# A change to a kernel

A Trainium2 kernel in raw Bass. Each change is traced through the code before it is run; then its result is given, and at the end why.

## The inputs

From the reference program:

~~~python
kernel_name = 'mk_conv_seq_d2_conv_nchw512_579db4'
~~~

The reference program's inputs, by name, type and shape:

~~~text
x: float32 [8, 512, 128, 128]
L0_conv_w_down: float32 [256, 2, 3, 3]
L0_conv_w_conv: float32 [8, 2]
L0_conv_w_up: float32 [512]
L1_conv_w_guide: float32 [128, 512]
L1_conv_w_fuse: float32 [512, 128]
L1_conv_bn_gamma: float32 [512]
L1_conv_bn_beta: float32 [512]
L1_conv_bn_mean: float32 [512]
L1_conv_bn_var: float32 [512]
~~~

## The kernel

This version passes the check below. Parts that the changes do not touch are left out, as marked.

~~~python
from contextlib import ExitStack
import concourse.bass as bass
import numpy as np
from concourse import mybir
F32 = mybir.dt.float32
BF16 = mybir.dt.bfloat16
ALU = mybir.AluOpType
ACT = mybir.ActivationFunctionType
AX = mybir.AxisListType
ds = bass.ds
P = 128
B, CH, H, W = 8, 512, 128, 128
HC, WC = H // 2, W // 2
PX = HC * WC
TILES = CH // 2 // P
XR = 16
CR = XR // 2
S = H // XR
U = S // 2
STEPS = TILES * S
CN = CR * WC
K, N = 8, 2
KM_ITERS, EM_ITERS = 10, 10
EPS, BN_EPS = 1e-6, 1e-5
CHUNKS = PX // P
BLK = 512
FEAT = 2 * K + 1
TAPS = [(i, ky, kx) for ky in (1, 2) for kx in (1, 0, 2) for i in range(2)] + \
    [(i, 0, kx) for kx in (0, 1, 2) for i in range(2)]
MAX_PE_TAPS = 14
def pe_taps(j, phase):
    return 9 if isinstance(j, int) and j == 0 else {"start": 12, "iterate": 14, "finish": 11}[phase]
def dve_taps(j, phase):
    return sorted(TAPS[pe_taps(j, phase):], key=lambda tap: tap[2] == 0)
C_ID, C_U, C_COEF, C_FIRST, C_LAST = 0, 128, 256, 384, 512
C_SEED, C_TRI, C_IOTA, C_PREF = 640, 656, 720, 728
C_ALL = 736
UP = (2 * HC) / (HC - 0.5)
PS_CONV, PS_T, PS_UP, PS_SMALL = 0, 1, 3, 7
SM_SUM, SM_Y1, SM_Y2 = 256, 320, 328
def shape_constants():
    def coords(n_in, n_out):
        at = np.linspace(0.0, n_in - 1.0, n_out).astype(np.float32)
        low = np.floor(at).astype(np.int64)
        return low, np.minimum(low + 1, n_in - 1), (at - low.astype(np.float32)).astype(np.float32)
# ... lines 46 to 70 left out
def build(nc, x, w_down, w_conv, w_up, w_guide, w_fuse, bn, consts, out):
    with ExitStack() as ctx:
        def sb(name, shape, dt=F32):
            return ctx.enter_context(nc.sbuf_tensor(name, shape, dt))
        def sem(name):
            return ctx.enter_context(nc.semaphore(name))
# ... lines 77 to 120 left out
        mu = sb("mu", [P, N, 2 * K])
        mu2 = sb("mu2", [P, N, K])
        varw = sb("varw", [P, N, K + 1])
        logs = sb("logs", [P, N, K + 1])
        ivar = sb("ivar", [P, N, K])
        coef = sb("coef", [P, N, 2 * K])
        cdiff = sb("cdiff", [P, 2 * K])
        lterm = sb("lterm", [P, N, K + 1])
        ldiff = sb("ldiff", [P, K + 1])
        lconst = sb("lconst", [P, 1])
        odds = sb("odds", [P, CHUNKS])
# ... lines 132 to 135 left out
        rn = sb("rn", [P, N])
# ... lines 137 to 147 left out
        ps = ctx.enter_context(nc.psum_tensor("ps", [P, 8, 512], F32))
# ... lines 149 to 168 left out
        up_taken = [sem(f"up_taken{i}") for i in range(2)]
        shifted = [sem(f"shifted{i}") for i in range(2)]
        result = [sem(f"result{i}") for i in range(2)]
        km_x = sem("km_x")
        km_t = [sem(f"km_t{h}") for h in range(2)]
        km_c = [sem(f"km_c{h}") for h in range(2)]
        km_g = sem("km_g")
        km_dve = sem("km_dve")
        km_pe = sem("km_pe")
        km_done = sem("km_done")
        v_ps = sem("v_ps")
        em_stat = sem("em_stat")
        em_stat_ps = sem("em_stat_ps")
        em_var = sem("em_var")
        em_logs = sem("em_logs")
        em_logp = sem("em_logp")
        em_exp = sem("em_exp")
        em_part = sem("em_part")
        em_sum = sem("em_sum")
        fin_dve = sem("fin_dve")
        fin_act = sem("fin_act")
        fin_pe = sem("fin_pe")
        params = sem("params")
        TABLE_DMAS, SETUP_DMAS = 2, 5
        xv = x.rearrange("b (t c i) (s r) w -> b t c i s (r w)", t=TILES, i=2, r=XR)
        ov = out.rearrange("b (t c i) (s r) w -> b t c i s (r w)", t=TILES, i=2, r=XR)
        def dram(view, b, t, s):
            return view[ds(b, 1), t, :, :, ds(s, 1), :].rearrange("a c i s f -> c (a i) (s f)")
        def dram_channel(view, b, t, s, i):
            return view[ds(b, 1), t, :, i, ds(s, 1), :].rearrange("a c s f -> c (a s f)")
        def stages(eng, stage_body):
            stage_body(0, 0, True, False, False)
            stage_body(1, 1, True, True, False)
            with eng.Fori(1, B // 2) as jj:
                for p in range(2):
                    stage_body(2 * jj + p, p, True, True, True)
            stage_body(B, 0, False, True, True)
            stage_body(B + 1, 1, False, False, True)
        def runs(em, eng, body):
            if not em:
                for t in range(TILES):
                    with eng.Fori(0, U) as u:
                        body(t, u, "none", 0)
                return
            body(0, 0, "start", 0)
            with eng.Fori(1, U) as u:
                body(0, u, "iterate", 2 * u - 2)
            with eng.Fori(0, 2) as u:
                body(1, u, "iterate", 2 * u + 2 * (U - 1))
            for u in range(2, U):
                body(1, u, "finish", 0)
        free_from_start = {"tensor": [*tp, *up_ps], "scalar": tc,
                           "vector": [conv_taken, *up_taken]}
        def wait_all(eng, *waits):
            waits = [(s_, v if isinstance(v, int) else eng.snap(v)) for s_, v in waits]
            for s_, v in waits:
                eng.wait_ge(s_, v)
            eng.sem_inc(passed)
        def diagonals(eng, t):
            for n, (i, ky, kx) in enumerate(TAPS[:MAX_PE_TAPS]):
                k = 9 * i + 3 * ky + kx
                if eng is nc.scalar:
                    eng.activation(taps[:, t, n, :], ident, ACT.Copy, scale=wd[:, t, k:k + 1])
                else:
                    eng.tensor_scalar(taps[:, t, n, :], ident, wd[:, t, k:k + 1], None, ALU.mult)
            eng.drain().then_inc(taps_ready, 1)
        block = ctx.enter_context(nc.Block())
        @block.sync
        def _(sp):
            sp.dma_start(cst[:, :], consts).then_inc(tables_in, 16)
            sp.dma_start(wd[:, :, :], w_down).then_inc(tables_in, 16)
            def load(b, t, s, h):
                sp.dma_start(xin[:, h, :, 1:XR + 1, :].rearrange("c i r w -> c i (r w)"),
                             dram(xv, b, t, s)).then_inc(x_in[h], 16)
            def load_again(b, t, s, h, i):
                sp.dma_start(xres[:, h, i, :, :].rearrange("c r w -> c (r w)"),
                             dram_channel(xv, b, t, s, i)).then_inc(xres_in[h][i], 16)
            load(0, 0, 0, 0)
            load(0, 0, 1, 1)
            for tile, src in ((wc[:, :, :].rearrange("c k n -> c (k n)"), w_conv), (wu[:, :, :], w_up),
                              (wg[:, :, :], w_guide), (wf[:, :, :], w_fuse), (bnp[:, :, :], bn)):
                sp.dma_start(tile, src).then_inc(setup_in, 16)
            def stage_body(j, do_conv, do_out, more_conv=True, more_out=True):
                def step(t, u, h, nb, nt, nu):
                    g = STEPS * j + S * t + 2 * u + h
                    o = g - 2 * STEPS
                    if do_conv and (nb == 0 or more_conv):
                        wait_all(sp,
                                 (conv_ps, g + 1),
                                 (xsummed, g + 1),
                                 (conv_done, g + 1))
                        wait_all(sp, (halo, g + 2))
                        load(j + nb, nt, 2 * nu + h, h)
                    if do_out:
                        for i in range(2):
                            sp.wait_ge(result[i], o + 1)
                            sp.dma_start(dram_channel(ov, j - 2, t, 2 * u + h, i),
                                         xres[:, h, i, :, :].rearrange("c r w -> c (r w)")) \
                                .then_inc(stored[h][i], 16)
                        if nb == 0 or more_out:
                            for i in range(2):
                                wait_all(sp, (stored[h][i],
                                              16 * (STEPS // 2 * (j - 2) + U * t + u + 1)))
                                load_again(j - 2 + nb, nt, 2 * nu + h, h, i)
                for t in range(TILES):
                    with sp.Fori(0, U - 1) as u:
                        for h in range(2):
                            step(t, u, h, 0, t, u + 1)
                    for h in range(2):
                        step(t, U - 1, h, *((0, t + 1, 0) if t + 1 < TILES else (1, 0, 0)))
            stage_body(0, True, False)
            stage_body(1, True, False)
            sp.wait_ge(km_done, 1)
            for h in range(2):
                for i in range(2):
                    load_again(0, 0, h, h, i)
            with sp.Fori(1, B // 2 - 1) as jj:
                for p in range(2):
                    stage_body(2 * jj + p, True, True)
            stage_body(B - 2, True, True)
            stage_body(B - 1, True, True, more_conv=False)
            stage_body(B, False, True)
            stage_body(B + 1, False, True, more_out=False)
            for h in range(2):
                for i in range(2):
                    sp.wait_ge(stored[h][i], 16 * B * STEPS // 2)
        @block.gpsimd
        def _(pool):
            pool.memset(ones[:, :], 1.0)
            pool.memset(feat[:, :, 2 * K], 1.0)
            pool.memset(stage[:, CR, :], 0.0)
            for p in range(2):
                pool.memset(conv[:, p, TILES * PX:], 0.0)
            pool.drain()
            pool.wait_ge(tables_in, 16 * TABLE_DMAS)
            diagonals(pool, 0)
            def halo_row(g, h, prev_count):
                wait_all(pool,
                         (conv_done, g - 1),
                         (x_in[1 - h], prev_count))
                pool.tensor_copy(xin[:, h, :, 0, :], xin[:, 1 - h, :, XR, :]).then_inc(halo, 1)
            def halo_zero(g):
                if not (isinstance(g, int) and g == 0):
                    wait_all(pool,
                             (conv_done, g - 1))
                pool.memset(xin[:, 0, :, 0, :], 0.0).then_inc(halo, 1)
            def stage_body(j, p, do_conv, do_em, do_out):
                def halos(t, u, top):
                    g = STEPS * j + S * t + 2 * u
                    landed = 8 * (STEPS * j + S * t) + 16 * u
                    if top:
                        halo_zero(g)
                    else:
                        halo_row(g, 0, landed)
                    halo_row(g + 1, 1, landed + 16)
                def rows(t, u, h):
                    o = STEPS * (j - 2) + S * t + 2 * u + h
                    wait_all(pool,
                             (tp[2], o + 1))
                    pool.tensor_copy(stage[:, 0, :], stage[:, CR, :])
                    pool.drain()
                    pool.tensor_copy(stage[:, 1:, :],
                                     conv[:, p, ds(t * PX + CN * (2 * u + h), CN + WC)]
                                     .rearrange("c (r w) -> c r w", w=WC)).then_inc(staged, 1)
                def weights(t, u, h):
                    o = STEPS * (j - 2) + S * t + 2 * u + h
                    pool.wait_ge(up_ps[1], o + 1)
                    pool.tensor_tensor(
                        interp[:, :, :],
                        cst[:, ds(C_COEF + XR * (2 * u + h), XR)].unsqueeze(2).to_broadcast([P, XR, W]),
                        cst[:, C_U:C_U + W].unsqueeze(1).to_broadcast([P, XR, W]),
                        ALU.mult).then_inc(interp_ready, 1)
                def round_(t, u, top):
                    if not do_out:
                        halos(t, u, top)
                        return
                    rows(t, u, 0)
                    if do_conv:
                        g = STEPS * j + S * t + 2 * u
                        landed = 8 * (STEPS * j + S * t) + 16 * u
                        if top:
                            halo_zero(g)
                        else:
                            halo_row(g, 0, landed)
                    weights(t, u, 0)
                    rows(t, u, 1)
                    if do_conv:
                        halo_row(g + 1, 1, landed + 16)
                    weights(t, u, 1)
                if do_out:
                    pool.wait_ge(conv_done, STEPS * (j - 1))
                for t in range(TILES):
                    round_(t, 0, True)
                    with pool.Fori(1, U) as u:
                        round_(t, u, False)
            stage_body(0, 0, True, False, False)
            stage_body(1, 1, True, True, False)
            pool.wait_ge(km_done, 1)
            with pool.Fori(1, B // 2) as jj:
                for p in range(2):
                    stage_body(2 * jj + p, p, True, True, True)
            stage_body(B, 0, False, True, True)
            stage_body(B + 1, 1, False, False, True)
        @block.scalar
        def _(act):
            for free in free_from_start["scalar"]:
                act.sem_inc(free)
            act.wait_ge(tables_in, 16 * TABLE_DMAS)
            diagonals(act, 1)
            def k_means():
                def copy_round(q):
                    for h in range(2):
                        act.wait_ge(km_t[h], q + 1)
                        if not (isinstance(q, int) and q == 0):
                            act.wait_ge(km_g, q)
                        act.activation(xnormT[:, h, :], ps[:, PS_T + h, 0:TILES * P], ACT.Copy) \
                            .then_inc(km_c[h], 1)
                copy_round(0)
                with act.Fori(1, CHUNKS // 2) as q:
                    copy_round(q)
            def stage_body(j, p, do_conv, do_em, do_out):
                def step(t, u, h, phase, em):
                    g = STEPS * j + S * t + 2 * u + h
                    o = g - 2 * STEPS
                    if do_out:
                        act.wait_ge(up_ps[1], o + 1)
                        act.wait_ge(tp[0], o + 2)
                        act.activation(pairs[:, CR, :], ps[:, PS_CONV, 0:P], ACT.Copy).then_inc(tc[0], 1)
                        for i in range(2):
                            act.wait_ge(tp[1 + i], o + 2)
                            act.activation(pairs[:, 4 * i:4 * i + 4, :].rearrange("c r w -> c (r w)"),
                                           ps[:, PS_T + i, :], ACT.Copy).then_inc(tc[1 + i], 1)
                    if phase == "iterate":
                        e = EM_ITERS * (j - 1) + em + h
                        act.wait_ge(em_var, (EM_ITERS + 1) * (j - 1) + em + h + 1)
                        act.activation(logs[:, :, :], varw[:, :, :], ACT.Ln).then_inc(em_logs, 1)
                        act.wait_ge(em_logp, e + 1)
                        for n in range(N):
                            r = act.activation(resp[:, n, :], logp[:, n, :], ACT.Exp,
                                               scale=-1.0 if n == 0 else 1.0)
                        r.then_inc(em_exp, 1)
                    if phase == "finish" and (u, h) == (2, 0):
                        act.wait_ge(fin_dve, 3 * (j - 1) + 1)
                        act.activation(small[:, 3, :], small[:, 2, :], ACT.Exp, scale=-1.0) \
                            .then_inc(fin_act, 1)
                    if do_out:
                        for i in range(2):
                            act.wait_ge(xres_in[h][i], 8 * (STEPS * (j - 2) + S * t) + 16 * u + 16)
                            c = xres[:, h, i, :, :].rearrange("c r w -> c (r w)")
                            act.activation(c, c, ACT.Identity, bias=shift[:, p, 2 * t + i:2 * t + i + 1]) \
                                .then_inc(shifted[i], 1)
                    if do_conv:
                        act.wait_ge(x_in[h], 8 * (STEPS * j + S * t) + 16 * u + 16)
                        for i in range(2):
                            act.activation(junk[:, :], xin[:, h, i, 1:, :].rearrange("c r w -> c (r w)"),
                                           ACT.Copy, accum_out=xsum[:, p, t, i, ds(2 * u + h, 1)])
                            d = act.drain()
                        d.then_inc(xsummed, 1)
                    if do_em and t == 0:
                        if phase == "start" and h == 0:
                            act.wait_ge(conv_done, STEPS * j)
                        for tile in range(TILES):
                            act.activation(junk[:, 0:CN],
                                           conv[:, 1 - p, ds(tile * PX + CN * (2 * u + h), CN)],
                                           ACT.Copy, accum_out=csum[:, tile, ds(2 * u + h, 1)])
                            act.drain()
                def round_(t, u, phase, em):
                    for h in range(2):
                        step(t, u, h, phase, em)
                if do_out:
                    act.wait_ge(params, j - 1)
                runs(do_em, act, round_)
# ... lines 441 to 452 left out
        def _(pe):
# ... lines 454 to 456 left out
            def k_means():
# ... lines 458 to 474 left out
                gram_round(CHUNKS // 2 - 1, False, True)
                def over_channels(col, weights, values, n):
                    pe.wait_ge(km_dve, n + 1)
                    for t in range(TILES):
                        m = pe.matmul(ps[:, PS_SMALL, col:col + K], weights(t), values[:, t, :],
                                      start=t == 0, stop=t == TILES - 1)
                    return m
# ... lines 482 to 499 left out
                pe.matmul(ps[:, PS_SMALL, 4 * K:5 * K], ones[0:K, :], kvd[:, :], start=True, stop=True) \
                    .then_inc(km_pe, 1)
                pe.wait_ge(km_done, 1)
            def means(p, blocks):
                per = CN // P
                for c in range(per * blocks[0], per * blocks[1]):
                    for t in range(TILES):
                        m = pe.matmul(ps[:, PS_SMALL, c * K:(c + 1) * K],
                                      conv[:, p, t * PX + c * P:t * PX + (c + 1) * P],
                                      mean_w[:, t, :], start=t == 0, stop=t == TILES - 1)
                return m
            def next_means(j, p, u, h):
                if (u, h) == (2, 0):
                    pe.wait_ge(fin_dve, 3 * (j - 1) + 1)
                elif (u, h) == (3, 0):
                    pe.wait_ge(fin_dve, 3 * (j - 1) + 3)
                elif (u, h) == (3, 1):
                    pe.wait_ge(params, j)
                blocks = {(2, 0): (0, 2), (2, 1): (2, 4), (3, 0): (4, 6), (3, 1): (6, S - 1)}[u, h]
                pe.wait_ge(conv_done, STEPS * j + S + blocks[1])
                means(p, blocks)
            def mixture_mean(b):
                pe.wait_ge(em_stat, 2 * b + 1)
                pe.matmul(ps[:, PS_SMALL, SM_SUM:SM_SUM + K], ones[:, :], part[:, 0, 0:K],
                          start=True, stop=True).then_inc(em_stat_ps, 1)
            def mixture_start(b):
                pe.wait_ge(em_stat, 2 * b + 2)
                for n, (weights, values) in enumerate((
                        (cst[:, C_FIRST:C_FIRST + P], feat[:, 0, 0:K]),
                        (cst[:, C_LAST:C_LAST + P], feat[:, CHUNKS - 1, 0:K]),
                        (ones[:, :], part[:, 0, 0:K]))):
                    m = pe.matmul(ps[:, PS_SMALL, SM_SUM + n * K:SM_SUM + (n + 1) * K], weights, values,
                                  start=True, stop=True)
                m.then_inc(em_stat_ps, 1)
            def excite_in(b):
                pe.wait_ge(fin_dve, 3 * b + 2)
                for n in range(2 * TILES):
                    m = pe.matmul(ps[:, PS_SMALL, SM_Y1:SM_Y1 + 1], wg[:, n, :],
                                  chmean[:, :, :].rearrange("c t i -> c (t i)")[:, n:n + 1],
                                  start=n == 0, stop=n == 2 * TILES - 1)
                m.then_inc(fin_pe, 1)
            def excite_out(b):
                pe.wait_ge(fin_dve, 3 * b + 3)
                for n in range(2 * TILES):
                    m = pe.matmul(ps[:, PS_SMALL, SM_Y2 + n:SM_Y2 + n + 1], wf[:, n, :],
                                  squeeze[:, :], start=True, stop=True)
                m.then_inc(fin_pe, 1)
            def stage_body(j, p, do_conv, do_em, do_out):
                def step(t, u, h, phase, em):
                    g = STEPS * j + S * t + 2 * u + h
                    o = g - 2 * STEPS
                    if do_out:
                        pe.wait_ge(staged, o + 1)
                        pe.wait_ge(conv_taken, g + 1 if do_conv else B * STEPS + 1)
                        pe.transpose(ps[:, PS_CONV, 0:P],
                                     stage[:, CR:CR + 2, :].rearrange("c r w -> c (r w)"), ident) \
# ... lines 556 to 565 left out
                    if do_conv:
                        pe.wait_ge(x_in[h], 8 * (STEPS * j + S * t) + 16 * u + 16)
                        pe.wait_ge(conv_taken, g + 1)
                        if do_out:
# ... lines 570 to 584 left out
                    if phase == "start":
                        if h == 0:
                            pe.wait_ge(conv_done, STEPS * j)
                            first = 0 if isinstance(j, int) and j == 1 else S - 1
                            means(1 - p, (first, S)).then_inc(v_ps, 1)
# ... lines 590 to 598 left out
                    def mixture_sums():
                        e = EM_ITERS * (j - 1) + em + h
                        pe.wait_ge(em_part, e + 1)
                        pe.matmul(ps[:, PS_SMALL, SM_SUM:SM_SUM + N * FEAT], ones[:, :],
                                  part[:, :, :].rearrange("c n k -> c (n k)"),
                                  start=True, stop=True).then_inc(em_sum, 1)
                    if phase == "iterate" and do_conv:
                        mixture_sums()
# ... lines 607 to 619 left out
                    if phase == "iterate" and not do_conv:
                        mixture_sums()
                def round_(t, u, phase, em):
                    for h in range(2):
                        step(t, u, h, phase, em)
# ... lines 625 to 634 left out
        def _(dve):
            def tt(out_, a, b, op):
                dve.tensor_tensor(out_, a, b, op)
                return dve.drain()
            def tsc(out_, a, s1, s2, op0, op1=ALU.bypass):
                dve.tensor_scalar(out_, a, s1, s2, op0, op1) if s2 is not None else \
                    dve.tensor_scalar(out_, a, s1, None, op0)
                return dve.drain()
            def stt(out_, a, s, b, op0, op1):
                dve.scalar_tensor_tensor(out_, a, s, b, op0, op1)
                return dve.drain()
            def red(out_, a, op=ALU.add):
                dve.tensor_reduce(out_, a, AX.X, op)
                return dve.drain()
            def recip(out_, a):
                dve.reciprocal(out_, a)
                return dve.drain()
# ... lines 652 to 654 left out
            def k_means():
# ... lines 656 to 661 left out
                def normalise(q):
                    for h in range(2):
                        if not (isinstance(q, int) and q == 0):
                            dve.wait_ge(km_t[h], q)
                        for t in range(TILES):
                            m = dve.tensor_scalar(xnorm[:, h, t, :],
                                                  conv[:, 0, ds(t * PX + P * (2 * q + h), P)],
                                                  lo[:, t:t + 1], hi[:, t:t + 1], ALU.subtract, ALU.mult)
                        m.then_inc(km_x, 1)
                normalise(0)
                with dve.Fori(1, CHUNKS // 2) as q:
                    normalise(q)
                dve.wait_ge(km_g, CHUNKS // 2)
                for a in range(TILES):
                    dve.tensor_copy(gram[:, a, :], ps[:, PS_UP + a, 0:TILES * P])
# ... lines 677 to 682 left out
                def wide(v, shape=(P, TILES, K)):
                    return v.unsqueeze(1 if v.shape[1] == K else 2).to_broadcast(list(shape))
# ... lines 685 to 714 left out
                dve.drain()
                tsc(kvd[:, :], ident[0:K, 0:K], kmv[:, 1:2], None, ALU.mult).then_inc(km_dve, 1)
                dve.wait_ge(km_pe, 3 * (KM_ITERS + 1) + PX // BLK + 1)
                dve.tensor_copy(kv[:, :], ps[:, PS_SMALL, 4 * K:5 * K])
                dve.drain()
                other = kv[:, :].unsqueeze(1).to_broadcast([P, K, K])
                own = kv[:, :].unsqueeze(2).to_broadcast([P, K, K])
                tt(klt[:, :, :], other, own, ALU.is_lt)
                tt(keq[:, :, :], other, own, ALU.is_equal)
                tt(keq[:, :, :], keq[:, :, :], cst[:, C_TRI:C_TRI + K * K].rearrange("c (k m) -> c k m", k=K),
                   ALU.mult)
                tt(klt[:, :, :], klt[:, :, :], keq[:, :, :], ALU.add)
                red(rank[:, :], klt[:, :, :])
                tt(kt[:, :, :], member[:, :, :], wide(rank[:, :]), ALU.mult)
                red(kbest[:, :], kt[:, :, :])
                tt(sorted_member[:, :, :], wide(kbest[:, :]), wide(cst[:, C_IOTA:C_IOTA + K]), ALU.is_equal)
                red(kbest[:, :], member_n[:, :, :])
                tt(mean_w[:, :, :], sorted_member[:, :, :], wide(kbest[:, :]), ALU.mult).then_inc(km_done, 1)
            f_ck = feat[:, :, :]
            f_kc = feat[:, :, :].rearrange("p c k -> p k c")
            def mixture_mean():
                got = ps[:, PS_SMALL, 0:CHUNKS * K].rearrange("p (c k) -> p c k", k=K)
                dve.tensor_copy(f_ck[:, :, 0:K], got)
                dve.tensor_reduce(part[:, 0, 0:K], got.rearrange("p c k -> p k c"), AX.X, ALU.add)
                dve.drain().then_inc(em_stat, 1)
            def mixture_variance():
                tsc(dmean[:, :], ps[:, PS_SMALL, SM_SUM:SM_SUM + K], 1.0 / PX, None, ALU.mult)
                d = f_ck[:, :, 0:K]
                tt(d, d, dmean[:, :].unsqueeze(1).to_broadcast([P, CHUNKS, K]), ALU.subtract)
                tt(f_ck[:, :, K:2 * K], d, d, ALU.mult)
                red(part[:, 0, 0:K], f_kc[:, K:2 * K, :]).then_inc(em_stat, 1)
            def mixture_start():
                dve.tensor_copy(mu[:, :, 0:K], ps[:, PS_SMALL, SM_SUM:SM_SUM + N * K]
                                .rearrange("p (n k) -> p n k", n=N))
                for n in range(N):
                    dve.tensor_scalar(varw[:, n, 0:K], ps[:, PS_SMALL, SM_SUM + N * K:SM_SUM + (N + 1) * K],
                                      1.0 / PX, EPS, ALU.mult, ALU.add)
                    dve.memset(varw[:, n, K:K + 1], 1.0 / N)
                dve.drain().then_inc(em_var, 1)
                tt(mu2[:, :, :], mu[:, :, 0:K], mu[:, :, 0:K], ALU.mult)
            def em_expect(e):
                dve.reciprocal(ivar[:, :, :], varw[:, :, 0:K])
                dve.drain()
                dve.tensor_tensor(coef[:, :, 0:K], mu[:, :, 0:K], ivar[:, :, :], ALU.mult)
                dve.tensor_scalar(coef[:, :, K:2 * K], ivar[:, :, :], -0.5, None, ALU.mult)
                dve.tensor_tensor(lterm[:, :, 0:K], mu2[:, :, :], ivar[:, :, :], ALU.mult)
                dve.drain()
                tt(cdiff[:, :], coef[:, 1, :], coef[:, 0, :], ALU.subtract)
                terms = prod[:, 0, :, :].rearrange("p f c -> p (f c)")[:, 0:CHUNKS * 2 * K] \
                    .rearrange("p (c f) -> p c f", f=2 * K)
                dve.tensor_tensor(terms, f_ck[:, :, 0:2 * K],
                                  cdiff[:, :].unsqueeze(1).to_broadcast([P, CHUNKS, 2 * K]), ALU.mult)
                dve.wait_ge(em_logs, e + 1)
                dve.tensor_tensor(lterm[:, :, 0:K], lterm[:, :, 0:K], logs[:, :, 0:K], ALU.add)
                dve.tensor_scalar(lterm[:, :, K], logs[:, :, K], -2.0, float(K * np.log(2 * np.pi)),
                                  ALU.mult, ALU.add)
                dve.drain()
                dve.tensor_reduce(odds[:, :], terms, AX.X, ALU.add)
                dve.tensor_tensor(ldiff[:, :], lterm[:, 0, :], lterm[:, 1, :], ALU.subtract)
                dve.drain()
                red(lconst[:, :], ldiff[:, :])
                tsc(lconst[:, :], lconst[:, :], 0.5, None, ALU.mult)
                dve.tensor_scalar(logp[:, 0, :], odds[:, :], lconst[:, 0:1], 0.0, ALU.add, ALU.max)
                dve.tensor_scalar(logp[:, 1, :], odds[:, :], lconst[:, 0:1], 0.0, ALU.add, ALU.min)
                dve.drain().then_inc(em_logp, 1)
            def em_sums(e):
                dve.wait_ge(em_exp, e + 1)
                tt(esum[:, :], resp[:, 0, :], resp[:, 1, :], ALU.add)
                recip(esum[:, :], esum[:, :])
                tt(resp[:, :, :], resp[:, :, :], esum[:, :].unsqueeze(1).to_broadcast([P, N, CHUNKS]),
                   ALU.mult)
                for n in range(N):
                    dve.tensor_tensor(prod[:, n, :, :], f_kc,
                                      resp[:, n, :].unsqueeze(1).to_broadcast([P, FEAT, CHUNKS]), ALU.mult)
                dve.drain()
                red(part[:, :, :], prod[:, :, :, :]).then_inc(em_part, 1)
            def em_update(e):
                dve.wait_ge(em_sum, e + 1)
                sums = ps[:, PS_SMALL, SM_SUM:SM_SUM + N * FEAT].rearrange("p (n k) -> p n k", n=N)
                dve.tensor_scalar(varw[:, :, K], sums[:, :, 2 * K], 1.0 / PX, None, ALU.mult)
                recip(rn[:, :], sums[:, :, 2 * K])
                tt(mu[:, :, :], sums[:, :, 0:2 * K], rn[:, :].unsqueeze(2).to_broadcast([P, N, 2 * K]),
                   ALU.mult)
                tt(mu2[:, :, :], mu[:, :, 0:K], mu[:, :, 0:K], ALU.mult)
                tt(varw[:, :, 0:K], mu[:, :, K:2 * K], mu2[:, :, :], ALU.subtract)
                tsc(varw[:, :, 0:K], varw[:, :, 0:K], EPS, EPS, ALU.add, ALU.max).then_inc(em_var, 1)
            def conv_edges(q):
                rows = conv[:, q, 0:TILES * PX].rearrange("c (t h w) -> c t h w", t=TILES, w=WC)
                cols = conv[:, q, 0:TILES * PX].rearrange("c (t h w) -> c t w h", t=TILES, w=WC)
                dve.tensor_reduce(cedge[:, 0, :], rows[:, :, 0:HC:HC - 1, :], AX.XY, ALU.add)
                dve.tensor_reduce(cedge[:, 1, :], cols[:, :, 0:WC:WC - 1, :], AX.XY, ALU.add)
                dve.tensor_reduce(cedge[:, 2, :], rows[:, :, 0:HC:HC - 1, 0:WC:WC - 1], AX.XY, ALU.add)
                dve.drain()
                tt(cedge[:, 0, :], cedge[:, 0, :], cedge[:, 1, :], ALU.add)
                stt(cedge[:, 0, :], cedge[:, 2, :], -0.25, cedge[:, 0, :], ALU.mult, ALU.add)
            def order_components():
                le, gt_, z, s0, s1 = (small[:, i, :] for i in (0, 1, 2, 4, 5))
                dve.tensor_tensor(mu[:, :, 0:K], mu[:, :, 0:K],
                                  dmean[:, :].unsqueeze(1).to_broadcast([P, N, K]), ALU.add)
                tt(le, varw[:, 0, 0:K], varw[:, 1, 0:K], ALU.is_le)
                tsc(gt_, le, -1.0, 1.0, ALU.mult, ALU.add)
                for n, first, second in ((0, le, gt_), (1, gt_, le)):
                    dve.tensor_tensor(s0, first, mu[:, 0, 0:K], ALU.mult)
                    tt(s1, second, mu[:, 1, 0:K], ALU.mult)
                    tt(s0, s0, s1, ALU.add)
                    if n == 0:
                        tt(z, s0, wc[:, :, n], ALU.mult)
                    else:
                        tt(s0, s0, wc[:, :, n], ALU.mult)
                        tt(z, z, s0, ALU.add).then_inc(fin_dve, 1)
            def gate_and_means(q):
                s0 = small[:, 4, :]
                tsc(s0, small[:, 3, :], 1.0, None, ALU.add)
                recip(s0, s0)
                tt(gt[:, :, :], sorted_member[:, :, :], s0.unsqueeze(1).to_broadcast([P, TILES, K]), ALU.mult)
                dve.tensor_reduce(gate[:, :], gt[:, :, :], AX.X, ALU.add)
                dve.tensor_reduce(cmean[:, :], csum[:, :, :], AX.X, ALU.add)
                dve.tensor_reduce(chmean[:, :, :].rearrange("c t i -> c (t i)"),
                                  xsum[:, q, :, :, :].rearrange("c t i s -> c (t i) s"), AX.X, ALU.add)
                dve.drain()
                stt(cmean[:, :], cedge[:, 0, :], -0.25, cmean[:, :], ALU.mult, ALU.add)
# ... lines 836 to 840 left out
                tt(chmean[:, :, :], chmean[:, :, :], gt[:, :, 0:2], ALU.add)
                tsc(chmean[:, :, :], chmean[:, :, :], 1.0 / (H * W), None, ALU.mult).then_inc(fin_dve, 1)
            def excite(q):
                y = small[:, 6, 0:2 * TILES]
                tt(y, ps[:, PS_SMALL, SM_Y2:SM_Y2 + 2 * TILES], bnp[:, 2, :], ALU.subtract)
                tt(y, y, inv_std[:, :], ALU.mult)
                tt(y, y, bnp[:, 0, :], ALU.mult)
                tt(y, y, bnp[:, 1, :], ALU.add)
                tsc(shift[:, q, :], y, 0.0, 6.0, ALU.max, ALU.min).then_inc(params, 1)
            def before_taps(b, q, u, h, phase, em):
                if phase == "start" and h == 1:
                    dve.wait_ge(em_stat_ps, 2 * b + 1)
                    mixture_variance()
                elif phase == "finish" and (u, h) == (2, 0):
                    order_components()
                    conv_edges(q)
                elif phase == "iterate":
                    em_expect(EM_ITERS * b + em + h)
                    em_sums(EM_ITERS * b + em + h)
            def after_output(b, q, u, h, phase, em):
                if phase == "start":
                    if h == 0:
                        dve.wait_ge(v_ps, b + 1)
                        mixture_mean()
                    else:
                        dve.wait_ge(em_stat_ps, 2 * b + 2)
                        mixture_start()
                elif phase == "finish":
                    if (u, h) == (2, 0):
                        dve.wait_ge(fin_act, b + 1)
                        gate_and_means(q)
                    elif (u, h) == (2, 1):
                        dve.wait_ge(fin_pe, 2 * b + 1)
                        tsc(squeeze[:, :], ps[:, PS_SMALL, SM_Y1:SM_Y1 + 1], 0.0, 6.0, ALU.max, ALU.min) \
                            .then_inc(fin_dve, 1)
                    elif (u, h) == (3, 0):
                        dve.wait_ge(fin_pe, 2 * b + 2)
                        excite(q)
                elif phase == "iterate":
                    em_update(EM_ITERS * b + em + h)
            def stage_body(j, p, do_conv, do_em, do_out):
                def step(t, u, h, phase, em):
                    g = STEPS * j + S * t + 2 * u + h
                    o = g - 2 * STEPS
                    before_taps(j - 1, 1 - p, u, h, phase, em)
                    if do_conv:
                        dve.wait_ge(x_in[h], 8 * (STEPS * j + S * t) + 16 * u + 16)
                        rows = conv[:, p, ds(t * PX + CN * (2 * u + h), CN)].rearrange(
                            "c (r w) -> c r w", w=WC)
                        acc = ps[:, PS_CONV, :].rearrange("c (r w) -> c r w", w=WC)
                        if do_out:
                            dve.wait_ge(staged, o + 1)
                            dve.wait_ge(conv_ps, g + 1)
                        dve.wait_ge(halo, g + 1)
                        for n, (i, ky, kx) in enumerate(dve_taps(j, phase)):
                            k = 9 * i + 3 * ky + kx
                            last = n == len(dve_taps(j, phase)) - 1
                            src = xin[:, h, i, ky:ky + XR - 1:2, 1:W - 2:2] if kx == 0 else \
                                xin[:, h, i, ky:ky + XR - 1:2, kx - 1:W:2]
                            to = rows[:, :, 1:] if kx == 0 else rows
                            if n > 0:
                                dve.scalar_tensor_tensor(to, src, wd[:, t, k:k + 1], to, ALU.mult, ALU.add)
                                d = dve.drain()
                            elif do_out:
                                dve.scalar_tensor_tensor(to, src, wd[:, t, k:k + 1], acc, ALU.mult, ALU.add)
                                dve.drain().then_inc(conv_taken, 1)
                            else:
                                dve.tensor_scalar(to, src, wd[:, t, k:k + 1], None, ALU.mult)
                                dve.drain()
                        if not do_out:
                            dve.wait_ge(conv_ps, g + 1)
                            dve.tensor_tensor(rows, rows, acc, ALU.add)
                            dve.drain().then_inc(conv_taken, 1)
                            d = dve.drain()
                        d.then_inc(conv_done, 1)
                    if do_out:
                        for i in range(2):
                            dve.wait_ge(shifted[i], o + 1)
                            for half in range(2):
                                if i == 0:
                                    dve.wait_ge(up_ps[half], o + 2)
                                sc = scale[:, p, 2 * t + i:2 * t + i + 1]
                                up = ps[:, PS_UP:PS_UP + 4, :].rearrange("c b n -> c (b n)")
                                spans = [(1, 9, 0)] if half == 0 else [(9, XR, CR), (0, 1, XR - 1)]
                                for r0, r1, pos in spans:
                                    dst = xres[:, h, i, r0:r1, :].rearrange("c r w -> c (r w)")
                                    m = dve.scalar_tensor_tensor(dst, up[:, pos * W:(pos + r1 - r0) * W],
                                                                 sc, dst, ALU.mult, ALU.add)
                                if i == 1:
                                    m.then_inc(up_taken[half], 1)
                            dve.drain().then_inc(result[i], 1)
                    after_output(j - 1, 1 - p, u, h, phase, em)
                def round_(t, u, phase, em):
                    for h in range(2):
                        step(t, u, h, phase, em)
                runs(do_em, dve, round_)
            stage_body(0, 0, True, False, False)
            dve.wait_ge(setup_in, 16 * SETUP_DMAS)
            tsc(inv_std[:, :], bnp[:, 3, :], BN_EPS, None, ALU.add).then_inc(bn_var, 1)
            k_means()
            dve.wait_ge(bn_root, 1)
            recip(inv_std[:, :], inv_std[:, :])
            stage_body(1, 1, True, True, False)
            with dve.Fori(1, B // 2) as jj:
                for p in range(2):
                    stage_body(2 * jj + p, p, True, True, True)
            stage_body(B, 0, False, True, True)
            stage_body(B + 1, 1, False, False, True)
def kernel(x, L0_conv_w_down, L0_conv_w_conv, L0_conv_w_up, L1_conv_w_guide, L1_conv_w_fuse,
           L1_conv_bn_gamma, L1_conv_bn_beta, L1_conv_bn_mean, L1_conv_bn_var):
    import concourse.bacc as bacc
    from concourse.bass_utils import run_bass_kernel_spmd
    def by_channel(v):
        v = np.asarray(v)
        v = v.reshape(TILES, P, 2, *v.shape[1:])
        return np.ascontiguousarray(np.moveaxis(v, 0, 1).reshape(P, TILES * 2, *v.shape[3:]))
    w_down = np.asarray(L0_conv_w_down).reshape(TILES, P, 18).transpose(1, 0, 2)
    w_conv = np.broadcast_to(np.asarray(L0_conv_w_conv).reshape(1, K * N), (P, K * N))
    w_up = by_channel(L0_conv_w_up).reshape(P, TILES, 2)
    w_guide = by_channel(np.asarray(L1_conv_w_guide).T)
    w_fuse = by_channel(L1_conv_w_fuse).transpose(2, 1, 0)
    bn = np.stack([by_channel(v) for v in (L1_conv_bn_gamma, L1_conv_bn_beta, L1_conv_bn_mean,
                                           L1_conv_bn_var)], axis=1)
    arrays = {"x": x, "w_down": w_down, "w_conv": w_conv, "w_up": w_up, "w_guide": w_guide,
# ... lines 965 to 967 left out
    args = [nc.dram_tensor(k, v.shape, mybir.dt.from_np(v.dtype), kind="ExternalInput").ap()
            for k, v in arrays.items()]
    args.append(nc.dram_tensor("out", (B, CH, H, W), F32, kind="ExternalOutput").ap())
# ... lines 971 to 974 left out
~~~

## The check

Each version is built for the chip and then run in the instruction-level simulator with its race detector on. The run must end, and the outputs must be finite and agree with the reference within bounds. A version can fail by a data race, a semaphore race, a deadlock, NaN or inf, wrong values, a read of memory that it has not written, or a refusal by the build. The simulator fills memory that was never written with NaN and refuses most reads of bytes that still belong to an earlier tile.

## Change 1, to the kernel above

~~~diff
--- before.py
+++ after.py
@@ -181,6 +181,9 @@
         em_stat_ps = sem("em_stat_ps")
         em_var = sem("em_var")
         em_logs = sem("em_logs")
+        em_mix = sem("em_mix")
+        em_coef = sem("em_coef")
+        em_const = sem("em_const")
         em_logp = sem("em_logp")
         em_exp = sem("em_exp")
         em_part = sem("em_part")
@@ -312,15 +315,39 @@
                     wait_all(pool,
                              (conv_done, g - 1))
                 pool.memset(xin[:, 0, :, 0, :], 0.0).then_inc(halo, 1)
+            def em_coefficients(e, mix):
+                pool.wait_ge(em_mix, mix + 1)
+                pool.tensor_tensor(coef[:, :, 0:K], mu[:, :, 0:K], ivar[:, :, :], ALU.mult)
+                pool.tensor_scalar(coef[:, :, K:2 * K], ivar[:, :, :], -0.5, None, ALU.mult)
+                pool.tensor_tensor(lterm[:, :, 0:K], mu2[:, :, :], ivar[:, :, :], ALU.mult)
+                pool.drain()
+                pool.tensor_tensor(cdiff[:, :], coef[:, 1, :], coef[:, 0, :], ALU.subtract)
+                pool.drain().then_inc(em_coef, 1)
+                pool.wait_ge(em_logs, e + 1)
+                pool.tensor_tensor(lterm[:, :, 0:K], lterm[:, :, 0:K], logs[:, :, 0:K], ALU.add)
+                pool.tensor_scalar(lterm[:, :, K], logs[:, :, K], -2.0, float(K * np.log(2 * np.pi)),
+                                   ALU.mult, ALU.add)
+                pool.drain()
+                pool.tensor_tensor(ldiff[:, :], lterm[:, 0, :], lterm[:, 1, :], ALU.subtract)
+                pool.drain()
+                width = K
+                while width > 1:
+                    width //= 2
+                    pool.tensor_tensor(ldiff[:, 0:width], ldiff[:, 0:width], ldiff[:, width:2 * width],
+                                       ALU.add)
+                    pool.drain()
+                pool.tensor_tensor(ldiff[:, 0:1], ldiff[:, 0:1], ldiff[:, K:K + 1], ALU.add)
+                pool.drain()
+                pool.tensor_scalar(lconst[:, :], ldiff[:, 0:1], 0.5, None, ALU.mult)
+                pool.drain().then_inc(em_const, 1)
             def stage_body(j, p, do_conv, do_em, do_out):
-                def halos(t, u, top):
-                    g = STEPS * j + S * t + 2 * u
+                def halo_of(t, u, h, top):
+                    g = STEPS * j + S * t + 2 * u + h
                     landed = 8 * (STEPS * j + S * t) + 16 * u
-                    if top:
+                    if top and h == 0:
                         halo_zero(g)
                     else:
-                        halo_row(g, 0, landed)
-                    halo_row(g + 1, 1, landed + 16)
+                        halo_row(g, h, landed + 16 * h)
                 def rows(t, u, h):
                     o = STEPS * (j - 2) + S * t + 2 * u + h
                     wait_all(pool,
@@ -338,32 +365,33 @@
                         cst[:, ds(C_COEF + XR * (2 * u + h), XR)].unsqueeze(2).to_broadcast([P, XR, W]),
                         cst[:, C_U:C_U + W].unsqueeze(1).to_broadcast([P, XR, W]),
                         ALU.mult).then_inc(interp_ready, 1)
-                def round_(t, u, top):
-                    if not do_out:
-                        halos(t, u, top)
-                        return
-                    rows(t, u, 0)
-                    if do_conv:
-                        g = STEPS * j + S * t + 2 * u
-                        landed = 8 * (STEPS * j + S * t) + 16 * u
-                        if top:
-                            halo_zero(g)
-                        else:
-                            halo_row(g, 0, landed)
-                    weights(t, u, 0)
-                    rows(t, u, 1)
-                    if do_conv:
-                        halo_row(g + 1, 1, landed + 16)
-                    weights(t, u, 1)
+                def round_(t, u, top, em=None):
+                    for h in range(2):
+                        if do_out:
+                            rows(t, u, h)
+                        if do_conv:
+                            halo_of(t, u, h, top)
+                        if em is not None:
+                            em_coefficients(EM_ITERS * (j - 1) + em + h, (EM_ITERS + 1) * (j - 1) + em + h)
+                        if do_out:
+                            weights(t, u, h)
                 if do_out:
                     pool.wait_ge(conv_done, STEPS * (j - 1))
-                for t in range(TILES):
-                    round_(t, 0, True)
-                    with pool.Fori(1, U) as u:
-                        round_(t, u, False)
+                if not do_em:
+                    for t in range(TILES):
+                        round_(t, 0, True)
+                        with pool.Fori(1, U) as u:
+                            round_(t, u, False)
+                    return
+                round_(0, 0, True)
+                with pool.Fori(1, U) as u:
+                    round_(0, u, False, 2 * u - 2)
+                round_(1, 0, True, 2 * (U - 1))
+                round_(1, 1, False, 2 * U)
+                for u in range(2, U):
+                    round_(1, u, False)
             stage_body(0, 0, True, False, False)
             stage_body(1, 1, True, True, False)
-            pool.wait_ge(km_done, 1)
             with pool.Fori(1, B // 2) as jj:
                 for p in range(2):
                     stage_body(2 * jj + p, p, True, True, True)
@@ -750,30 +778,28 @@
                     dve.tensor_scalar(varw[:, n, 0:K], ps[:, PS_SMALL, SM_SUM + N * K:SM_SUM + (N + 1) * K],
                                       1.0 / PX, EPS, ALU.mult, ALU.add)
                     dve.memset(varw[:, n, K:K + 1], 1.0 / N)
-                dve.drain().then_inc(em_var, 1)
+                dve.drain()
+                tt(mu2[:, :, :], mu[:, :, 0:K], mu[:, :, 0:K], ALU.mult).then_inc(em_var, 1)
+                recip(ivar[:, :, :], varw[:, :, 0:K]).then_inc(em_mix, 1)
+            def em_update(e):
+                dve.wait_ge(em_sum, e + 1)
+                sums = ps[:, PS_SMALL, SM_SUM:SM_SUM + N * FEAT].rearrange("p (n k) -> p n k", n=N)
+                dve.tensor_scalar(varw[:, :, K], sums[:, :, 2 * K], 1.0 / PX, None, ALU.mult)
+                recip(rn[:, :], sums[:, :, 2 * K])
+                tt(mu[:, :, :], sums[:, :, 0:2 * K], rn[:, :].unsqueeze(2).to_broadcast([P, N, 2 * K]),
+                   ALU.mult)
                 tt(mu2[:, :, :], mu[:, :, 0:K], mu[:, :, 0:K], ALU.mult)
+                tt(varw[:, :, 0:K], mu[:, :, K:2 * K], mu2[:, :, :], ALU.subtract)
+                tsc(varw[:, :, 0:K], varw[:, :, 0:K], EPS, EPS, ALU.add, ALU.max).then_inc(em_var, 1)
+                recip(ivar[:, :, :], varw[:, :, 0:K]).then_inc(em_mix, 1)
             def em_expect(e):
-                dve.reciprocal(ivar[:, :, :], varw[:, :, 0:K])
-                dve.drain()
-                dve.tensor_tensor(coef[:, :, 0:K], mu[:, :, 0:K], ivar[:, :, :], ALU.mult)
-                dve.tensor_scalar(coef[:, :, K:2 * K], ivar[:, :, :], -0.5, None, ALU.mult)
-                dve.tensor_tensor(lterm[:, :, 0:K], mu2[:, :, :], ivar[:, :, :], ALU.mult)
-                dve.drain()
-                tt(cdiff[:, :], coef[:, 1, :], coef[:, 0, :], ALU.subtract)
+                dve.wait_ge(em_coef, e + 1)
                 terms = prod[:, 0, :, :].rearrange("p f c -> p (f c)")[:, 0:CHUNKS * 2 * K] \
                     .rearrange("p (c f) -> p c f", f=2 * K)
-                dve.tensor_tensor(terms, f_ck[:, :, 0:2 * K],
-                                  cdiff[:, :].unsqueeze(1).to_broadcast([P, CHUNKS, 2 * K]), ALU.mult)
-                dve.wait_ge(em_logs, e + 1)
-                dve.tensor_tensor(lterm[:, :, 0:K], lterm[:, :, 0:K], logs[:, :, 0:K], ALU.add)
-                dve.tensor_scalar(lterm[:, :, K], logs[:, :, K], -2.0, float(K * np.log(2 * np.pi)),
-                                  ALU.mult, ALU.add)
-                dve.drain()
-                dve.tensor_reduce(odds[:, :], terms, AX.X, ALU.add)
-                dve.tensor_tensor(ldiff[:, :], lterm[:, 0, :], lterm[:, 1, :], ALU.subtract)
-                dve.drain()
-                red(lconst[:, :], ldiff[:, :])
-                tsc(lconst[:, :], lconst[:, :], 0.5, None, ALU.mult)
+                tt(terms, f_ck[:, :, 0:2 * K], cdiff[:, :].unsqueeze(1).to_broadcast([P, CHUNKS, 2 * K]),
+                   ALU.mult)
+                red(odds[:, :], terms)
+                dve.wait_ge(em_const, e + 1)
                 dve.tensor_scalar(logp[:, 0, :], odds[:, :], lconst[:, 0:1], 0.0, ALU.add, ALU.max)
                 dve.tensor_scalar(logp[:, 1, :], odds[:, :], lconst[:, 0:1], 0.0, ALU.add, ALU.min)
                 dve.drain().then_inc(em_logp, 1)
@@ -788,16 +814,6 @@
                                       resp[:, n, :].unsqueeze(1).to_broadcast([P, FEAT, CHUNKS]), ALU.mult)
                 dve.drain()
                 red(part[:, :, :], prod[:, :, :, :]).then_inc(em_part, 1)
-            def em_update(e):
-                dve.wait_ge(em_sum, e + 1)
-                sums = ps[:, PS_SMALL, SM_SUM:SM_SUM + N * FEAT].rearrange("p (n k) -> p n k", n=N)
-                dve.tensor_scalar(varw[:, :, K], sums[:, :, 2 * K], 1.0 / PX, None, ALU.mult)
-                recip(rn[:, :], sums[:, :, 2 * K])
-                tt(mu[:, :, :], sums[:, :, 0:2 * K], rn[:, :].unsqueeze(2).to_broadcast([P, N, 2 * K]),
-                   ALU.mult)
-                tt(mu2[:, :, :], mu[:, :, 0:K], mu[:, :, 0:K], ALU.mult)
-                tt(varw[:, :, 0:K], mu[:, :, K:2 * K], mu2[:, :, :], ALU.subtract)
-                tsc(varw[:, :, 0:K], varw[:, :, 0:K], EPS, EPS, ALU.add, ALU.max).then_inc(em_var, 1)
             def conv_edges(q):
                 rows = conv[:, q, 0:TILES * PX].rearrange("c (t h w) -> c t h w", t=TILES, w=WC)
                 cols = conv[:, q, 0:TILES * PX].rearrange("c (t h w) -> c t w h", t=TILES, w=WC)
@@ -876,8 +892,6 @@
                     elif (u, h) == (3, 0):
                         dve.wait_ge(fin_pe, 2 * b + 2)
                         excite(q)
-                elif phase == "iterate":
-                    em_update(EM_ITERS * b + em + h)
             def stage_body(j, p, do_conv, do_em, do_out):
                 def step(t, u, h, phase, em):
                     g = STEPS * j + S * t + 2 * u + h
@@ -913,6 +927,8 @@
                             dve.drain().then_inc(conv_taken, 1)
                             d = dve.drain()
                         d.then_inc(conv_done, 1)
+                    if phase == "iterate" and do_conv:
+                        em_update(EM_ITERS * (j - 1) + em + h)
                     if do_out:
                         for i in range(2):
                             dve.wait_ge(shifted[i], o + 1)
@@ -929,6 +945,8 @@
                                 if i == 1:
                                     m.then_inc(up_taken[half], 1)
                             dve.drain().then_inc(result[i], 1)
+                    if phase == "iterate" and not do_conv:
+                        em_update(EM_ITERS * (j - 1) + em + h)
                     after_output(j - 1, 1 - p, u, h, phase, em)
                 def round_(t, u, phase, em):
                     for h in range(2):
~~~

### Trace

1. The hunks in order.
   - Semaphores: `em_mix`, `em_coef` and `em_const` are added.
   - Pool: a new `em_coefficients` touches `coef`, `lterm`, `cdiff`, `ldiff`, `lconst` and reads `mu`, `mu2`, `ivar`, `logs`. `halos` becomes `halo_of`.
   - Pool: `round_` gains `em`, the loops split when `do_em`, and `pool.wait_ge(km_done, 1)` is removed.
   - DVE: `mixture_start` orders `mu2` before `em_var` and then makes `ivar`. `em_update` makes `ivar` as well. `em_expect` shrinks.
   - DVE: `em_update` moves from `after_output` to after the convolution (with `do_conv`) or after the output (without it).

2. Counts. S = 8, U = 4, STEPS = 16, EM_ITERS = 10.
   - Pool calls with em: `round_(0, u, False, 2 * u - 2)` for u = 1..3 gives em+h = 0..5. `2 * (U - 1)` = 6 gives 6 and 7, and `2 * U` = 8 gives 8 and 9.
   - The DVE's `runs` uses 2u-2 for u = 1..3 and then 2u+6 for u = 0, 1: the same ten steps at the same (t, u, h).
   - `em_mix` rises once in `mixture_start` and ten times in `em_update`, so 11 per image. Pool waits for 11(j-1)+em+h+1: 1 first, 10 at the tenth step of image 0, 12 at the first step of image 1. Count 11 has no waiter, and 12 comes from the next `mixture_start`.
   - `em_coef` and `em_const` rise once per e and the DVE waits for e+1, from 1 to 80. Each new semaphore has a single incrementing engine, so no other increment can satisfy a wait.

3. First reads on Pool. Who writes `mu`, `mu2`, `ivar` before `pool.wait_ge(em_mix, mix + 1)` passes? In `mixture_start`, `mu` and `varw` are followed by `dve.drain()`, then `tt` drains `mu2`, then `recip(ivar...)` drains and increments `em_mix`. In `em_update` the order is `mu`, `mu2`, `varw`, `ivar`, each drained. `logs` is read only after `em_logs` >= e+1, and the increment sits on the Ln activation itself. Every byte is written under the name that is read.

4. Pool to itself. The Trainium skill's GPSIMD page says consecutive Pool instructions are no barrier between cores, although each core keeps its own 16 partitions. All the new operands are per-partition at the same partitions, and every dependent pair has `pool.drain()` between its members. The three operations before the first drain write `coef[0:K]`, `coef[K:2K]` and `lterm[0:K]`, which are disjoint. The second group writes `lterm[0:K]` and column K, also disjoint.
   The tree on `ldiff` (K+1 = 9 columns): width 4 adds 4..7 to 0..3, width 2 adds 2..3, width 1 adds column 1, then column 8 is added. That is the sum of all nine, times 0.5, as before.
   No operand lies in PSUM, so the rule that GpSimd cannot access PSUM holds.

5. Overwrites by the DVE. Could `em_update(e)` overwrite `mu`, `mu2` or `ivar` while Pool still reads them? The reads of `ivar` and `mu2` for `lterm`, and of `mu` for `coef`, precede the drain before `cdiff`, hence precede `em_coef`. The DVE passes `em_coef` before `em_part`, and `em_update` waits for `em_sum` later still. The change to `mu` in `order_components` and the next image's `mixture_start` lie after e = 9 on the DVE's queue, so they are covered too.

6. Overwrites by Pool and ACT. Pool's next `cdiff` and `lconst` follow `em_mix` of the next update. Before that increment the DVE has read `cdiff` in a drained `tt`, and read `lconst` for `logp` before `dve.drain().then_inc(em_logp, 1)`. ACT's next Ln write to `logs` needs the next `em_var`, which comes after the DVE passed `em_const`, itself after Pool's `logs` reads drained. The `varw` write in `em_update` needs ACT's Ln finished: em_logs -> Pool -> em_const -> DVE supplies that order even though the DVE no longer waits for `em_logs` itself.

7. `em_var` rises before `recip(ivar...)`, so ACT and the DVE may both read `varw`. These two SBUF reads do not conflict. The next write to `varw` is ordered as in step 6.

8. The removed `km_done` wait. At j = 2 Pool waits only for `conv_done` >= 16, which stage 0 alone provides, before k-means. Can Pool therefore reach stage 2 during k-means? Pool's stage 1 now waits for `em_mix` 1..10, and the DVE increments that only after `k_means()`, whose end increments `km_done`, and after `v_ps` from PE. The old order is therefore implied. Stage 1 itself never stood behind that wait.

9. Deadlock with `do_out` and `do_conv`, step g. Pool does rows(g), halo(g), em(g), weights(g).
   - em(g) needs `em_mix` from the DVE's step g-1 and `em_logs` from ACT.
   - ACT first waits for `up_ps[1]` >= o+1, meaning the up result of step g-1, whose weights Pool already issued. Then it waits for this step's `tp`, which needs `staged` from rows(g), issued before em(g).
   - The DVE waits for `em_coef` and `em_const`, then ACT's Exp, then does `em_sums`; PE's `mixture_sums()` under `do_conv` is printed ahead of left-out lines 607-619. The DVE's taps need `halo` g+1, already issued.
   - `em_update(e)` now precedes the output, and the output of g needs weights(g), which needs em(g) and `up_ps[1]` >= o+1, the up result of step g-1. No cycle appears in the printed lines.

10. Deadlock in stage B (`do_conv` false): `mixture_sums()` comes at the end of PE's step, and `em_update` comes after the DVE's output. PE's up step needs weights(g), behind em(g), which needs `em_mix` from the end of DVE step g-1. That step's output depended on weights(g-1), already issued.

11. Stage 1 (no output): halo(g+1) now lies behind em(g). Take g = 18, e = 0: halo(18) needs `conv_done` >= 17 and step 17's load. em(0) needs `em_mix` 1 and `em_logs` 1, both reached after `mixture_start` at the end of step 17. The DVE's taps at 18 need `halo` >= 19, already issued. SP's load for 19 needs `halo` of 18 and `conv_done` 18. The load for 20 waits for halo(19), which follows em(0), and em(0) needs no load beyond those already satisfied. For the last, `round_(1, 3, False)`, no em call remains. Halo counts and order are unchanged: zero row when `top and h == 0`, otherwise `landed + 16 * h`.

12. PSUM bank 7. `em_update` reads `PS_SMALL` after `em_sum`; the next PE write there in the iterations waits for a later `em_part`. From `finish` onward `next_means` waits for `fin_dve`, which the DVE increments after the last update. The output in banks 3 to 6 is untouched. PE's lines 556-584 and 590-619 are left out and are not guessed at.

13. Weighing. No ordering gap, miscount or illegal operand was found. The riskiest new access is Pool's read of `mu`, `mu2` and `ivar` against `em_update`, closed by `dve.wait_ge(em_coef, e + 1)` on one side and `recip(ivar[:, :, :], varw[:, :, 0:K]).then_inc(em_mix, 1)` on the other. The remaining risk is a wait in the unseen PE lines. The forecast is a pass.

Verdict before the run: it passes the check (chance of passing: 88 in 100).

### Result

The version passed the check.

## Why change 1 passed

A near version failed with a data race:

~~~text
RaceCondition: Single-core race (core 0)
READ(mu) without proper synchronization with prior op WRITE(mu) which is DVE instruction #445, but this READ is only synchronized with DVE instructions through #444.
Prior Instruction I-8116 : DVE TensorCopy wait:S[em_stat_ps]>=2 out=[dt.float32@mu_set:[[32, 128], [16, 2], [1, 8]]] in=[dt.float32@ps_set+3840:[[4096, 128], [1, 16]]] 
Current Instruction I-8121 : DVE TensorTensor out=[dt.float32@mu2_set:[[16, 128], [1, 16]]] in=[dt.float32@mu_set:[[32, 128], [16, 2], [1, 8]], dt.float32@mu_set:[[32, 128], [16, 2], [1, 8]]] op=AluOpType.mult 
~~~

From that version to this one:

~~~diff
--- before.py
+++ after.py
@@ -779,4 +779,5 @@
                                       1.0 / PX, EPS, ALU.mult, ALU.add)
                     dve.memset(varw[:, n, K:K + 1], 1.0 / N)
+                dve.drain()
                 tt(mu2[:, :, :], mu[:, :, 0:K], mu[:, :, 0:K], ALU.mult).then_inc(em_var, 1)
                 recip(ivar[:, :, :], varw[:, :, 0:K]).then_inc(em_mix, 1)
~~~

The place that could most easily have broken is `mixture_start`, which the change rewrote. Before the change, `dve.drain().then_inc(em_var, 1)` stood between the `mu`/`varw` writes and the `mu2` multiply, so it was both the signal and the fence. The change moves the increment onto the drain that `tt` issues after the `mu2` multiply, and the fence survives only because a bare `dve.drain()` is left in its place.

The near version lacks exactly that line. Its message names the pair: the DVE `TensorCopy` that writes `mu` from PSUM (#445, I-8116) and the `TensorTensor` that multiplies `mu` into `mu2` (I-8121), synchronized only through #444. The copy, two `tensor_scalar` and two `memset` operations precede the multiply with no drain.

The deciding rule is that a DVE read of what an earlier DVE instruction wrote needs its own ordering. The simulator's race detector enforces it, as the message shows, and the Trainium skill's VectorE page says the automatic pipeline flush is not a data-visibility fence. `tt` drains only after its operation, so it cannot protect its own inputs.

The same drain covers `varw` before `recip(ivar[:, :, :], varw[:, :, 0:K])`. The drain inside `tt` then covers `mu2` before `em_var`, and the one inside `recip` covers `ivar` before `em_mix` releases Pool.

On a chip. No chip run of this version is shown, and a pass in the simulator leaves that open.

The trace in hindsight. The forecast was right. Step 3 decided it: it reads `mu` and `varw` as "followed by `dve.drain()`" before `tt` makes `mu2`, which is the line the near version lacks. It treated that drain chiefly as cover for Pool's reads; the near run shows the DVE's own read of `mu` needs it first. Step 13 ranked Pool against `em_update` as riskiest, a different pair. Recounted: ten em steps per image, 11 `em_mix` increments, `em_coef` and `em_const` reaching 80, nine `ldiff` columns. Step 12 has one slip: it calls PE's lines 556-584 and 590-619 left out, but lines 566-569 and 599-606 of them, `mixture_sums()` included, are printed. Steps 9, 10 and 12 rested partly on left-out PE lines; the pass settles, for the simulator, the deadlock and PSUM doubts left there.

To carry over. When a semaphore increment moves off a `drain()` onto a later operation, check that a drain still stands between the earlier writes and that operation's own inputs, on the same engine. A helper that drains after its operation does not order what it reads.
